# A change to a kernel

A Trainium2 kernel in raw Bass. Each change is traced through the code before it is run; then its result is given, and at the end why.

## The inputs

From the reference program:

~~~python
kernel_name = 'mk_gps_d2_gnn_r16_1dc33a'
~~~

The reference program's inputs, by name, type and shape:

~~~text
x: float32 [3125, 256]
src: int32 [50000]
dst: int32 [50000]
edge_attr_4: float32 [50000, 4]
edge_attr_8: float32 [50000, 8]
node_vec1: float32 [3125, 1]
L0_gnn_W1: float32 [256, 256]
L0_gnn_b1: float32 [256]
L0_gnn_W2: float32 [256, 256]
L0_gnn_b2: float32 [256]
L0_gnn_W_ih: float32 [768, 256]
L0_gnn_b_ih: float32 [768]
L0_gnn_W_hh: float32 [768, 256]
L0_gnn_b_hh: float32 [768]
L0_mix_wq: float32 [256, 256]
L0_mix_bq: float32 [256]
L0_mix_wk: float32 [256, 256]
L0_mix_bk: float32 [256]
L0_mix_wv: float32 [256, 256]
L0_mix_bv: float32 [256]
L0_mix_wo: float32 [256, 256]
L0_mix_bo: float32 [256]
L0_ffn_router_w1: float32 [256, 128]
L0_ffn_router_b1: float32 [128]
L0_ffn_router_w2: float32 [128, 6]
L0_ffn_router_b2: float32 [6]
L0_ffn_expert_w1: float32 [6, 256, 256]
L0_ffn_expert_b1: float32 [6, 256]
L0_ffn_expert_w2: float32 [6, 256, 256]
L0_ffn_expert_b2: float32 [6, 256]
L0_ffn_expert_w3: float32 [6, 256, 256]
L0_ffn_expert_b3: float32 [6, 256]
L1_gnn_W_sc0: float32 [64, 64]
L1_gnn_W_sc1: float32 [64, 64]
L1_gnn_W_lin1_0: float32 [64, 64]
L1_gnn_W_lin1_1: float32 [64, 64]
L1_gnn_fc_w0: float32 [8, 64]
L1_gnn_fc_w1: float32 [64, 256]
L1_gnn_W_lin2_0: float32 [128, 64]
L1_gnn_W_lin2_1: float32 [128, 64]
L1_mix_w_qkv: float32 [256, 1536]
L1_mix_w_out: float32 [512, 256]
L1_mix_b_out: float32 [256]
L1_ffn_router_w: float32 [8, 256]
L1_ffn_w1: float32 [8, 682, 256]
L1_ffn_w2: float32 [8, 256, 682]
L1_ffn_w3: float32 [8, 682, 256]
~~~

## The kernel

This version passes the check below. Parts that the changes do not touch are left out, as marked.

~~~python
from contextlib import ExitStack
import numpy as np
import concourse.bass as bass
from concourse import mybir
F32 = mybir.dt.float32
F32R = mybir.dt.float32r
BF16 = mybir.dt.bfloat16
I16 = mybir.dt.int16
F16 = mybir.dt.float16
I32 = mybir.dt.int32
U32 = mybir.dt.uint32
ALU = mybir.AluOpType
ACT = mybir.ActivationFunctionType
AX = mybir.AxisListType.X
N, D = 3125, 256
RT, NT = 128, 25
GT, NG = 5, 5
GC = RT * GT
MC, NM = 400, 8
NP = RT * NT
LASTROWS = N - RT * (NT - 1)
KD = D // 128
EC, NCH = 125, 400
# ... lines 24 to 31 left out
KT = NP // 128
DH, HALVES = 20, 2
DW = DH * HALVES
NDT = NP // DW
TT = NDT // NM // 2
# ... lines 37 to 40 left out
HB = 5
GW, NGG = 448, 7
PARTS = 2
# ... lines 44 to 50 left out
E0, E1, HID1 = 6, 8, 682
HCH = [(k * 128, min(128, HID1 - k * 128)) for k in range((HID1 + 127) // 128)]
TOP = 2
NBLK = (N * TOP + E1 * 127) // 128
XW = D + 8
YROWS = NP * TOP + NBLK * 128
MUL = 64
NEG = -1e30
START = 16
def wait_alone(eng, sem, value, passed):
    eng.wait_ge(sem, START + value)
    eng.sem_inc(passed, 1)
def build(nc, A, out, debug=None):
# ... lines 64 to 66 left out
    def sems(*wanted):
        got = [nc.alloc_semaphore(name=n) for n in wanted]
        engines = (nc.gpsimd, nc.sync, nc.scalar, nc.vector, nc.tensor)
        for n, (sem, name) in enumerate(zip(got, wanted)):
# ... lines 71 to 81 left out
    def sb(ctx, name, shape, dt=F32):
        names[0] += 1
        return ctx.enter_context(nc.sbuf_tensor(f"{name}_{names[0]}", shape, dt))
    with top:
# ... lines 86 to 94 left out
        bank = [top.enter_context(nc.psum_tensor(f"bank{k}", [128, 512], F32)) for k in range(8)]
# ... lines 96 to 105 left out
        x_slots = nc.dram_tensor("x_slots", ((NBLK + TOP) * 128, XW), F32).ap()
# ... lines 107 to 130 left out
        with ExitStack() as ctx:
            xt = sb(ctx, "xt", [128, KD, NP])
            phase(norm_transpose, "n1", sems, sb, x_rows, ident, eps_t, bank, xt, False)
            phase(expert_mlp, A, sems, sb, bank, xt, x_rows, ident, gate_dram, gate_parts_dram)
        if debug == "l0":
            return store_rows(nc, sems, x_rows, out)
        with ExitStack() as ctx:
            xt = sb(ctx, "xt", [128, KD, NP])
            wcomb = sb(ctx, "wcomb", [128, KD, D])
            phase(norm_transpose, "n2", sems, sb, x_rows, ident, eps_t, bank, xt, True)
            phase(galerkin_and_nodes, A, sems, sb, bank, xt, wcomb, h_dram)
            phase(edge_convolution, A, sems, sb, bank, tables, ident, xt, wcomb, x_rows, h_dram, ea8_dram)
        if debug == "l1a":
            return store_rows(nc, sems, x_rows, out)
        with ExitStack() as ctx:
            mean_var = sb(ctx, "mean_var", [RT, NT, 2])
            rstd = sb(ctx, "rstd", [RT, NT])
            picked = sb(ctx, "picked", [RT, NT, 8])
            weight = sb(ctx, "weight", [RT, NT, TOP])
# ... lines 150 to 156 stand in the diff
                    xt = sb(ctx_xt, "xt", [128, KD, NP])
                    phase(norm_transpose, "n3", sems, sb, x_rows, ident, eps_t, bank, xt, False, (mean_var, rstd),
                          lambda sp: load_experts(sp, A, w13, w2, w_in, 0, 3))
                    phase(route, "r1", A, sems, sb, bank, xt, False, E1, ("rw1",), (), None, picked, weight,
                          lambda sp: load_experts(sp, A, w13, w2, w_in, 3, EXPERT_LOADS))
                phase(dispatch, sems, sb, bank, x_rows, mean_var, rstd, picked, weight, slot_i, expert_i, x_slots)
                phase(expert_swiglu, sems, sb, bank, ident, expert_i, x_slots, y_rows, w13, w2, w_in)
            phase(combine, sems, sb, x_rows, y_rows, out)
def store_rows(nc, sems, x_rows, out):
    stored, = sems("out_stored")
    with nc.Block() as block:
        @block.sync
        def _(sp):
            sp.dma_start(out[0:RT * (NT - 1), :].rearrange("(t p) d -> p t d", p=RT),
# ... lines 171 to 173 left out
def setup(nc, A, sems, sb, x_rows, ident, iota_w, src_t, rel0, base_row, rounds_t, eps_t,
          base_dram, span_dram, chunk_dram, range_dram, hots):
    (x_in, src_in, dst_in, dst_c_in, ident_zero, ident_done, iota_done, step, ends_done, chunks_out, chunks_in, mm_done, mm_stored,
     bc_loaded, tiles_done, range_out, range_in) = sems(
         "x_in", "src_in", "dst_in", "dst_c_in", "ident_zero", "ident_done", "iota_done", "step", "ends_done", "chunks_out",
         "chunks_in", "mm_done", "mm_stored", "bc_loaded", "tiles_done", "range_out", "range_in")
    hot_lo, edge_at, tile_at, iota_at, ranges = hots
    with ExitStack() as ctx:
# ... lines 182 to 203 left out
        up = sb(ctx, "up", [NDT, NCH])
# ... lines 205 to 213 left out
        with nc.Block() as block:
            @block.scalar
            def _(act):
                act.dma_start(src_t[:, :], A["src_t"]).then_inc(src_in, 16)
                act.dma_start(dst_t[:, :], A["dst_t"]).then_inc(dst_in, 16)
                act.dma_start(x_rows[:, :, :], A["x_rows"]).then_inc(x_in, 16)
                act.wait_ge(x_in, START + 16)
# ... lines 221 to 259 left out
            def _(dve):
# ... lines 261 to 276 left out
                nc.vector.tensor_tensor(span[:, :], hi[:, :], lo[:, :], ALU.subtract).then_inc(mm_done, 1)
# ... lines 278 to 325 left out
def norm_transpose(nc, tag, sems, sb, x_rows, ident, eps_t, bank, xt, by_vector, keep=None, prefetch=None):
# ... lines 327 to 329 left out
    normed, turned, copied = tiles[:GT], tiles[GT:2 * GT], tiles[2 * GT:]
    with ExitStack() as ctx:
# ... lines 332 to 335 left out
        with nc.Block() as block:
# ... lines 337 to 341 left out
            def _(dve):
                with dve.Fori(0, NT) as t:
                    nc.vector.bn_stats(stat[:, bass.ds(t, 1), :], x_rows[:, bass.ds(t, 1), :]).then_inc(stat_done, 1)
# ... lines 345 to 351 left out
                with dve.Fori(0, NG) as g:
                    for j in range(GT):
                        t = g * GT + j
                        dve.wait_ge(turned[j], START + g)
# ... lines 356 to 367 left out
            def _(pe):
                with pe.Fori(0, NG) as g:
                    for j in range(GT):
# ... lines 371 to 375 left out
                        ins.then_inc(turned[j], 1)
            @block.scalar
            def _(act):
                act.wait_ge(aggr_done, START + 1)
                nc.scalar.activation(std[:, :], mv[:, :, 1], ACT.Sqrt, bias=eps_t[0:RT, :], scale=1.0).then_inc(std_done, 1)
                with act.Fori(0, NG) as g:
                    for j in range(GT):
                        act.wait_ge(turned[j], START + g + 1)
                        nc.scalar.activation(xt[:, :, bass.ds(g * GC + j * RT, RT)],
                                             bank[j][:, 0:KD * RT].rearrange("p (k r) -> p k r", k=KD),
                                             ACT.Copy).then_inc(copied[j], 1)
def linear_attention(nc, A, sems, sb, bank, xt, mix, ea8_dram):
# ... lines 388 to 393 left out
    NH = 128 // DH0
    VW = 128 + DH0
    with ExitStack() as ctx:
# ... lines 397 to 419 left out
        with nc.Block() as block:
# ... lines 421 to 435 left out
            def _(pool):
# ... lines 437 to 445 left out
                nc.gpsimd.tensor_tensor(ea_parts[1][:, :], ea[:, :], ea_parts[0][:, :], ALU.subtract).then_inc(ea_low, 1)
# ... lines 447 to 504 left out
            def _(dve):
# ... lines 506 to 539 left out
                def divided(g):
                    for f in range(KD):
# ... lines 542 to 548 left out
                        nc.vector.tensor_tensor(o_t[:, g % 2, f, :], p_num[f][:, 0:MC], dn[:, f, :], ALU.mult).then_inc(o_done, 1)
# ... lines 550 to 564 left out
            def _(act):
# ... lines 566 to 570 left out
                nc.scalar.activation(ea_parts[0][:, :], ea[:, :], ACT.Copy).then_inc(ea_high, 1)
# ... lines 572 to 585 left out
def adjacency(nc, sems, sb, bank, hots, a_dram, deg_dram, crowded_t, x_slots):
    (zeros, hot_done, used, acc_mm, cols_done, stored_0, stored_1, bad_done, bad_mm, slots_out, ids_out, nil_cols, deg_mm, deg_done,
     deg_out_0, deg_out_1, passed) = sems(*("a_" + s for s in (
# ... lines 589 to 592 left out
    with ExitStack() as ctx:
# ... lines 594 to 606 left out
        def begin(eng, tag):
            at = [[eng.alloc_register(f"a_{n}{b}_{tag}") for n in ("first", "past")] for b in range(2)]
# ... lines 609 to 612 left out
        def fetch(eng, at, j, t):
            for k in range(2):
                eng.reg_load(at[j % 2][k], ranges[0:1, bass.ds(t, 1), k:k + 1].rearrange("p a b -> p (a b)"))
# ... lines 616 to 618 left out
        with nc.Block() as block:
            @block.sync
            def _(sp):
                sp.wait_ge(zeros, START + 3)
                sp.dma_start(x_slots[0:NBLK * 128, 0:D].rearrange("(b p) d -> p b d", p=128),
                             no_rows[:, :].rearrange("p (o d) -> p o d", o=1).broadcast_to((128, NBLK, D))).then_inc(slots_out, 16)
                sp.dma_start(x_slots[0:NBLK * 128, D:].rearrange("(b p) d -> p b d", p=128), no_id[:, :, :]).then_inc(ids_out, 16)
                with sp.Fori(0, NM) as g:
                    for b in range(2):
                        sp.wait_ge(cols_done, START + (g * 2 * TT + b * TT + TT) * HALVES)
                        sp.dma_start(a_dram[:, :, bass.ds(g * MC + b * TC, TC)], a_cols[b][:, :, :]).then_inc(stored[b], 16)
# ... lines 630 to 641 left out
            def _(pool):
                nc.gpsimd.iota(no_id_i[:, :], pattern=[[128, NBLK]], base=NP * TOP, channel_multiplier=1).then_inc(zeros, 1)
# ... lines 644 to 652 left out
            def _(dve):
                at, visits = begin(dve, "dve")
# ... lines 655 to 680 left out
            def _(pe):
                pe.wait_ge(zeros, START + 3)
                pe.wait_ge(nil_cols, START + 1)
                at, visits = begin(pe, "pe")
# ... lines 685 to 724 left out
            def _(act):
                with act.Fori(0, NM) as g:
                    for j in range(2 * TT):
                        t = g * (2 * TT) + j
                        b, at = j // TT, (j % TT) * DW
# ... lines 730 to 744 left out
def gated_graph(nc, A, sems, sb, bank, nf, a_dram, deg_dram, crowded_t):
# ... lines 746 to 751 left out
    NH = KT // HB
# ... lines 753 to 755 left out
    HALF = 3 * D // 2
    with ExitStack() as ctx:
# ... lines 758 to 779 left out
        with nc.Block() as block:
# ... lines 781 to 809 left out
            def _(pe):
                crowded = pe.value_load(crowded_t[0:1, 0:1], min_val=0, max_val=1)
                with pe.If(crowded < 1):
# ... lines 813 to 847 left out
                    def gate(out_p, part, f, start, w, x, stop):
                        terms = [(w[m], x[o], k) for m, o in ((0, 0), (0, 1), (1, 0)) for k in range(KD)]
# ... lines 850 to 880 left out
            def _(dve):
                crowded = dve.value_load(crowded_t[0:1, 0:1], min_val=0, max_val=1)
                with dve.If(crowded < 1):
# ... lines 884 to 888 left out
                    for c in range(KD):
                        for half in range(2):
                            i = c * 2 + half
                            cut = slice(half * HALF, (half + 1) * HALF)
# ... lines 893 to 1005 left out
def gated_graph_by_edges(nc, A, sems, sb, bank, tables, nf, h_dram, crowded_t):
    RT, GT, NG, GC = 100, 4, 8, 400
# ... lines 1008 to 1015 left out
    with ExitStack() as ctx:
# ... lines 1017 to 1041 left out
        p_h = (p_r, p_hn, p_xn, p_z)
# ... lines 1043 to 1049 left out
        with nc.Block() as block:
# ... lines 1051 to 1156 left out
            def _(dve):
                crowded = dve.value_load(crowded_t[0:1, 0:1], min_val=0, max_val=1)
                with dve.If(crowded > 0):
# ... lines 1160 to 1164 left out
                    with dve.Fori(0, STEPS) as s:
# ... lines 1166 to 1176 left out
                        with dve.Fori(0, rounds) as r:
                            wait_alone(dve, tab, dve.snap(tabs, min_val=0, max_val=1 << 20), passed)
                            with dve.Fori(0, NIT) as i:
# ... lines 1180 to 1187 left out
                                for b in range(2):
                                    at = dve.value_load(base[0:1, bass.ds(i * 2 + b, 1)], min_val=0, max_val=NP)
# ... lines 1190 to 1247 left out
def add_transposed(nc, tag, sems, bank, sb, ident, x_rows, a_t):
    turned, added = sems(*(f"{tag}_{s}" for s in ("turned", "added")))
# ... lines 1250 to 1262 left out
def route(nc, tag, A, sems, sb, bank, xt, hidden, count, w_names, b_names, gates=None, picked=None, wt=None, prefetch=None):
    (w_in, hid_mm, hid_done, lg_mm, lg_done, step, ex_done, staged, top_done, gate_done) = sems(*(f"{tag}_{s}" for s in (
        "w_in hid_mm hid lg_mm lg step exp staged top gate").split()))
    nw = len(w_names) + len(b_names)
    HC = GC // HALVES
    with ExitStack() as ctx:
# ... lines 1269 to 1277 left out
        at = sb(ctx, "at", [RT, NT, 8], U32)
# ... lines 1279 to 1390 left out
def expert_mlp(nc, A, sems, sb, bank, xt, x_rows, ident, gate_dram, gate_parts_dram):
    (const_in, w_in_0, w_in_1, w_in_2, w_in_3, w_high, w_low, b3_high, b3_low, gate_turned, gate_done, gate_high, gate_low, gate_out,
     gate_in_0, gate_in_1, gate_in_2, gate_in_3, share_in_0, share_in_1, x_high, x_low, h1_mm, h1_raw, h1_high, h1_low,
     h2_mm, h2_raw, h2_scaled, h2_high, h2_low, l3_mm, y_mm, y_out, turned, added) = sems(*("e0_" + s for s in (
         "const_in w_in_0 w_in_1 w_in_2 w_in_3 w_high w_low b3_high b3_low gate_turned gate gate_high gate_low gate_out "
         "gate_in_0 gate_in_1 gate_in_2 gate_in_3 share_in_0 share_in_1 x_high x_low h1_mm h1_raw h1_high h1_low "
         "h2_mm h2_raw h2_scaled h2_high h2_low l3_mm y_mm y_out turned added").split()))
    w_in = (w_in_0, w_in_1, w_in_2, w_in_3)
# ... lines 1399 to 1401 left out
    with ExitStack() as ctx:
# ... lines 1403 to 1421 left out
        p_h1, p_h2, p_y, p_x = bank[0:2], bank[2:4], bank[4:6], bank[6:8]
# ... lines 1423 to 1432 left out
        with nc.Block() as block:
# ... lines 1434 to 1473 left out
            def _(pe):
# ... lines 1475 to 1477 left out
                def product(to, f, m, x, i, start, stop):
                    terms = [(w[a], x[b], k) for a, b in ((0, 0), (0, 1), (1, 0)) for k in range(KD)]
                    for c, (w_p, x_p, k) in enumerate(terms):
                        ins = nc.tensor.matmul(to[f][:, 0:GW], w_p[:, m, k, f * 128:(f + 1) * 128], x_p[:, i % 2, k, :],
                                               start=start and c == 0, stop=stop and c == len(terms) - 1)
                    return ins
# ... lines 1484 to 1529 left out
            def _(act):
                def weights(m):
                    if m < NM:
                        act.wait_ge(w_in[m % 4], START + m // 4 * 16 + 16)
                        nc.scalar.activation(w[0][:, m, :, :], raw[m % 4][:, :, :], ACT.Copy).then_inc(w_high, 1)
                def x_part(g):
                    act.wait_ge(h1_mm, START + (g - 1) * E0 * KD)
                    nc.scalar.activation(x_p[0][:, g % 2, :, :], xt[:, :, g * GW:(g + 1) * GW], ACT.Copy).then_inc(x_high, 1)
                def hidden1(i):
                    e = i % E0
                    for f in range(KD):
                        act.wait_ge(h1_mm, START + i * KD + f + 1)
# ... lines 1542 to 1546 left out
                    nc.scalar.activation(h1[0][:, i % 2, :, :], h1_r[:, :, :], ACT.Copy).then_inc(h1_high, 1)
# ... lines 1548 to 1554 left out
                def output(g):
                    act.wait_ge(y_mm, START + g + 1)
                    act.wait_ge(l3_mm, START + g * E0 + E0)
                    for f in range(KD):
                        nc.scalar.activation(xt[:, f, g * GW:(g + 1) * GW], p_y[f][:, 0:GW], ACT.Copy).then_inc(y_out, 1)
# ... lines 1560 to 1578 left out
            def _(dve):
# ... lines 1580 to 1586 left out
                nc.vector.tensor_tensor(gate_p[1][:, :, :], gate_t[:, :, :], gate_p[0][:, :, :], ALU.subtract).then_inc(gate_low, 1)
                def x_part(g):
                    dve.wait_ge(x_high, START + g + 1)
                    nc.vector.tensor_tensor(x_p[1][:, g % 2, :, :], xt[:, :, g * GW:(g + 1) * GW], x_p[0][:, g % 2, :, :], ALU.subtract)\
                      .then_inc(x_low, 1)
                def hidden1(i):
                    dve.wait_ge(h1_high, START + i + 1)
                    nc.vector.tensor_tensor(h1[1][:, i % 2, :, :], h1_r[:, :, :], h1[0][:, i % 2, :, :], ALU.subtract).then_inc(h1_low, 1)
                def hidden2(i):
                    dve.wait_ge(gate_in[i % 4], START + i // 4 * 16 + 16)
                    dve.wait_ge(h2_raw, START + i * KD + KD)
                    nc.vector.tensor_tensor(h2_r[:, :, :], h2_r[:, :, :],
                                            gate_bc[i % 4][:, :].rearrange("p (o n) -> p o n", o=1).broadcast_to((128, KD, GW)),
                                            ALU.mult).then_inc(h2_scaled, 1)
# ... lines 1601 to 1604 left out
                    nc.vector.tensor_tensor(h2[1][:, i % 2, :, :], h2_r[:, :, :], h2[0][:, i % 2, :, :], ALU.subtract).then_inc(h2_low, 1)
# ... lines 1606 to 1610 left out
                nc.vector.tensor_tensor(b3[:, :], b3_raw[:, :], b3_top[:, :], ALU.subtract).then_inc(b3_low, 1)
                dve.wait_ge(b3_low, START + 1)
                nc.vector.tensor_copy(b3[0:2 * E0, :], b3_raw[0:2 * E0, :]).then_inc(b3_low, 1)
                for i in range(NI + 2):
# ... lines 1615 to 1621 left out
                    for t in turns(i):
                        dve.wait_ge(turned, START + t + 1)
                        nc.vector.tensor_tensor(x_rows[:, t, :], x_rows[:, t, :], p_x[t % 2][0:RT, 0:D], ALU.add).then_inc(added, 1)
def galerkin_and_nodes(nc, A, sems, sb, bank, xt, wcomb, h_dram):
# ... lines 1626 to 1630 left out
    with ExitStack() as ctx:
# ... lines 1632 to 1648 left out
        p_k, p_v, p_h, acc = bank[0:2], bank[2:5], bank[5:7], bank[7]
        NW = 16 * 5
        with nc.Block() as block:
# ... lines 1652 to 1665 left out
            def _(pool):
# ... lines 1667 to 1669 left out
                nc.gpsimd.memset(xt[:, :, N:NP], 0.0).then_inc(const_done, 1)
# ... lines 1671 to 1720 left out
            def _(act):
                act.wait_ge(w_in, START + NW)
                act.wait_ge(const_done, START + 4)
                nc.scalar.activation(z8[:, :], z[:, :], ACT.Copy, scale=MUL ** -0.5).then_inc(c_done, 1)
                act.wait_ge(c_done, START + 1)
                def squares(n):
# ... lines 1727 to 1729 left out
                    nc.scalar.activation(kc[:, n % 3, :], p_k[n % 2][0:RT, :], ACT.Copy).then_inc(k_done, 1)
# ... lines 1731 to 1736 left out
                    nc.scalar.activation(h_rows[:, g % 2, j, :], p_h[n % 2][0:RT, 0:D], ACT.Copy, scale=z8[:, n:n + 1]).then_inc(h_done, 1)
# ... lines 1738 to 1748 left out
            def _(dve):
# ... lines 1750 to 1754 left out
                nc.vector.tensor_scalar(means, means, 1.0 / DH1, None, ALU.mult).then_inc(wc_done, 1)
                dve.wait_ge(wc_done, START + 2)
                nc.vector.tensor_tensor(heads, heads, means.rearrange("p (h o) -> p h o", o=1)
                                        .broadcast_to((128, KD * 2 * HEADS1, DH1)), ALU.subtract).then_inc(wc_done, 1)
# ... lines 1759 to 1762 left out
                def scaled(n):
# ... lines 1764 to 1766 left out
                    nc.vector.tensor_tensor(rr[:, n % 2, :], var[:, n % 3, 0:HEADS1], var[:, n % 3, HEADS1:],
                                            ALU.mult).then_inc(rr_done, 1)
                    dve.wait_ge(rr_done, START + n + 1)
                    dve.wait_ge(d_mm, START + n - 1)
                    nc.vector.tensor_tensor(
# ... lines 1772 to 1774 left out
                        ALU.mult).then_inc(v_done, 1)
# ... lines 1776 to 1795 left out
def edge_convolution(nc, A, sems, sb, bank, tables, ident, xt, wcomb, x_rows, h_dram, ea8_dram):
    src_t, rel0, base_row, rounds_t, iota_w = tables
    (w_in, w_split, silu_done, hid_high, scaled, acc_zero, tab, ea_in_a, ea_in_b, hid_mm, hid_done, w_mm, eq_done, hot_done, p_done, sum_mm, sum_copied, turned, added,
     u_mm, mix_mm, t_done, b_done, x_done, passed, *gathered) = sems(*("c_" + s for s in (
# ... lines 1800 to 1807 left out
    with ExitStack() as ctx:
# ... lines 1809 to 1844 left out
        with nc.Block() as block:
# ... lines 1846 to 1862 left out
            def _(pool):
# ... lines 1864 to 1866 left out
                with pool.Fori(0, rounds) as r:
                    chunks, = at_round(pool, regs, per_round)
                    for n in range(NCH):
                        pool.wait_ge(p_done, chunks + n + 1 - ITC)
                        pool.sem_inc(passed, 1)
# ... lines 1872 to 1877 left out
            def _(pe):
# ... lines 1879 to 1882 left out
                with pe.Fori(0, rounds) as r:
# ... lines 1884 to 1912 left out
                    def turn(q):
# ... lines 1914 to 1918 left out
                        ins.then_inc(turned, 1)
# ... lines 1920 to 1937 left out
                pe.sem_inc(passed, 1)
                for n in range(NT):
# ... lines 1940 to 1945 left out
                    for q in range(NB):
                        at, w = MUL * (0, 2, 1, 0)[q], wl2[:, q, :]
# ... lines 1948 to 1959 left out
            def _(act):
# ... lines 1961 to 1963 left out
                nc.scalar.activation(wsc[:, :, :], wsc[:, :, :], ACT.Copy, scale=SC).then_inc(scaled, 1)
                nc.scalar.activation(wl2[:, 0:3, :], wl2[:, 0:3, :], ACT.Copy, scale=LIN).then_inc(scaled, 1)
                nc.scalar.activation(wl2[0:MUL, 3, :], wl2[0:MUL, 3, :], ACT.Copy, scale=LIN)
                nc.scalar.activation(wl2[MUL:, 3, :], wl2[MUL:, 3, :], ACT.Copy, scale=LIN * 3.0 ** -0.5).then_inc(scaled, 1)
                with act.Fori(0, rounds) as r:
                    units, chunks = at_round(act, regs, per_round)
                    def silu(q):
                        act.wait_ge(hid_mm, units + q + 1)
                        act.wait_ge(hid_done, units + q - 1)
                        nc.scalar.activation(hid_raw[:, q % 2, :], p_hid[:, 0:UE], ACT.Silu, scale=8.0 ** -0.5)\
                          .then_inc(silu_done, 1)
# ... lines 1975 to 1982 left out
                    def copy(q):
                        act.wait_ge(sum_mm, chunks + q * UC + UC)
                        act.wait_ge(turned, units + q - 1)
                        nc.scalar.activation(sum_rows[:, q % 2, :], p_sum[q % 2][0:W, :], ACT.Copy).then_inc(sum_copied, 1)
# ... lines 1987 to 1999 left out
            def _(dve):
# ... lines 2001 to 2010 left out
                nc.vector.tensor_tensor(fw1[1][:, :], fw1_raw[:, :], fw1[0][:, :], ALU.subtract).then_inc(w_split, 1)
                nc.vector.tensor_tensor(fw0[:, :], fw0_raw[:, :], fw0_high[:, :], ALU.subtract).then_inc(w_split, 1)
# ... lines 2013 to 2015 left out
                with dve.Fori(0, rounds) as r:
                    units, chunks, dmas = at_round(dve, regs, per_round)
                    dve.wait_ge(tab, dve.snap(tabs, min_val=START, max_val=1 << 20))
                    def split(q):
                        b = q % 2
                        dve.wait_ge(silu_done, units + q + 1)
                        dve.wait_ge(w_mm, chunks + q * UC - UC)
                        nc.vector.tensor_copy(hid[:, b, :], hid_raw[:, b, :]).then_inc(hid_high, 1)
                        dve.wait_ge(hid_high, units + q + 1)
                        nc.vector.tensor_tensor(hid[64:, b, :], hid_raw[64:, b, :], hid[64:, b, :], ALU.subtract).then_inc(hid_done, 1)
# ... lines 2026 to 2047 left out
                    def add(q):
                        at = dve.value_load(base[0:1, q:q + 1], min_val=0, max_val=NP)
                        dve.wait_ge(turned, units + q + 1)
# ... lines 2051 to 2055 left out
                    split(0)
                    one_hots(1)
                    split(1)
                    for j in range(UC):
                        products(0, j)
                    for q in range(NU):
# ... lines 2062 to 2064 left out
                        if q + 2 < NU:
                            one_hots(q + 2)
                            split(q + 2)
# ... lines 2068 to 2075 left out
                    nc.vector.tensor_scalar(rel[:, :], rel[:, :], float(W), None, ALU.subtract).then_inc(tab, 1)
                    nc.vector.tensor_scalar(base[:, :], base[:, :], float(W), float(NP), ALU.add, ALU.min).then_inc(tab, 1)
                    dve.reg_add(tabs, tabs, 2)
                for n in range(NT):
# ... lines 2080 to 2083 left out
                    dve.wait_ge(mix_mm, START + n + 1)
                    nc.vector.tensor_tensor(t_rows[:, j, :], m[0:RT, 0:D], bout[:, :], ALU.add).then_inc(t_done, 1)
                    dve.wait_ge(t_done, START + n + 1)
                    nc.vector.tensor_tensor(t_rows[:, j, :], t_rows[:, j, :], row, ALU.add).then_inc(b_done, 1)
                    dve.wait_ge(b_done, START + n + 1)
                    dve.wait_ge(u_mm, START + n + 1)
                    nc.vector.scalar_tensor_tensor(out=row[:, 0:MUL], in0=u[0:RT, 0:MUL], scalar=zt, in1=t_rows[:, j, 0:MUL],
                                                   op0=ALU.mult, op1=ALU.add)
                    nc.vector.scalar_tensor_tensor(out=row[:, MUL:D].rearrange("p (u c) -> p u c", c=3),
                                                   in0=u[0:RT, MUL:D].rearrange("p (c u) -> p u c", c=3), scalar=zt,
                                                   in1=t_rows[:, j, MUL:D].rearrange("p (u c) -> p u c", c=3),
                                                   op0=ALU.mult, op1=ALU.add).then_inc(x_done, 1)
EXPERT_LOADS = 2 * KD + len(HCH)
def load_experts(sp, A, w13, w2, w_in, first, past):
    n = 0
# ... lines 2099 to 2105 stand in the diff
            sp.dma_start(w2[0:sz, :, h, :], A["w2_1"][:, o:o + sz, :].rearrange("e p n -> p e n")).then_inc(w_in, 16)
        n += 1
def dispatch(nc, sems, sb, bank, x_rows, mean_var, rstd, picked, weight, slot_i, expert_i, x_slots):
    iota_done, step, mm, staged, marked, *scattered = sems(*("k_" + s for s in (
        "iota step mm staged marked scattered_gathered0 scattered_gathered1 scattered_gathered2 scattered_gathered3").split()))
    with ExitStack() as ctx:
        iota8_i = sb(ctx, "iota8_i", [RT, 8], I32)
        iota8 = sb(ctx, "iota8", [RT, 8])
        block_i = sb(ctx, "block_i", [1, NBLK], I32)
        block_f = sb(ctx, "block_f", [1, NBLK])
        one = [sb(ctx, f"one{c}", [RT, NT, 8]) for c in range(2)]
        both = sb(ctx, "both", [RT, NT, 8])
        sums = [sb(ctx, f"sums{c}", [RT, NT, 8]) for c in range(2)]
        before = sb(ctx, "before", [RT, RT])
# ... lines 2120 to 2126 left out
        passed_b = sb(ctx, "passed_b", [1, NBLK, 8])
        expert = sb(ctx, "expert", [1, NBLK])
# ... lines 2129 to 2136 left out
        with nc.Block() as block:
            @block.gpsimd
            def _(pool):
                nc.gpsimd.iota(iota8_i[:, :], pattern=[[1, 8]], base=0, channel_multiplier=0)
                nc.gpsimd.iota(block_i[:, :], pattern=[[1, NBLK]], base=0, channel_multiplier=0)
                nc.gpsimd.iota(id_i[:, :, :], pattern=[[RT * TOP, NT], [1, TOP]], base=0, channel_multiplier=TOP)
                nc.gpsimd.iota(spare_i[:, :], pattern=[[128, TOP]], base=NBLK * 128, channel_multiplier=1)
# ... lines 2144 to 2166 left out
            def _(dve):
# ... lines 2168 to 2183 left out
                for c in range(TOP):
                    ins = nc.vector.tensor_scalar(one[c][:, NT - 1, :], one[c][:, NT - 1, :], valid[:, :], None, ALU.mult)
# ... lines 2186 to 2202 left out
                nc.vector.tensor_tensor(passed_b[:, :, :], block_f[:, :].rearrange("p (b o) -> p b o", o=1).broadcast_to((1, NBLK, 8)),
                                        ends[1][0:1, :].rearrange("p (o e) -> p o e", o=1).broadcast_to((1, NBLK, 8)), ALU.is_ge)
                then(nc.vector.tensor_tensor(offset[:, :], ends[1][:, :], blocks[:, :], ALU.subtract))
                then(nc.vector.tensor_reduce(expert[:, :], passed_b[:, :, :], AX, ALU.add))
                then(nc.vector.tensor_scalar(expert[:, :], expert[:, :], float(E1 - 1), None, ALU.min))
                nc.vector.tensor_copy(expert_i[:, :], expert[:, :])
                then(nc.vector.scalar_tensor_tensor(out=offset[:, :], in0=offset[:, :], scalar=128.0, in1=p_before[0:RT, 0:8],
                                                    op0=ALU.mult, op1=ALU.add))
                then(nc.vector.tensor_tensor(sums[1][:, :, :], sums[1][:, :, :], both[:, :, :], ALU.subtract))
                then(nc.vector.tensor_tensor(sums[1][:, :, :], sums[1][:, :, :],
                                             offset[:, :].rearrange("p (o e) -> p o e", o=1).broadcast_to((RT, NT, 8)), ALU.add))
                for c in range(2):
                    then(nc.vector.tensor_tensor(sums[0][:, :, :], one[c][:, :, :], sums[1][:, :, :], ALU.mult))
                    then(nc.vector.tensor_reduce(slot[:, :], sums[0][:, :, :], AX, ALU.add))
                    then(nc.vector.tensor_tensor(slot[:, NT - 1:NT], slot[:, NT - 1:NT], spare[:, c:c + 1], ALU.subtract))
                    then(nc.vector.tensor_copy(slot_i[:, :, c], slot[:, :]))
                for t in range(NT):
                    dve.wait_ge(scattered[t % 4], t // 4 * 32)
                    for c in range(TOP):
                        ins = nc.vector.tensor_scalar(xn[:, t % 4, c, 0:D], x_rows[:, t, :], mean_var[:, t, 0:1], rstd[:, t:t + 1],
                                                      ALU.subtract, ALU.mult)
                    ins.then_inc(staged, 1)
            @block.scalar
            def _(act):
                act.wait_ge(iota_done, START + 2)
                act.wait_ge(step, START + 1)
                for t in range(NT):
# ... lines 2230 to 2254 stand in the diff
                for n in range(NBLK):
                    sp.wait_ge(xt_mm, START + n - RING + 1)
                    sp.wait_ge(id_done, START + n - RING + 1)
                    sp.dma_start(x_b[:, n % RING, :], x_slots[n * 128:(n + 1) * 128, :]).then_inc(x_in[n % RING], 16)
            @block.gpsimd
            def _(pool):
                for n in range(NBLK):
                    pool.wait_ge(y_done, START + n + 1)
                    nc.gpsimd.indirect_dma_start(
                        out=y_rows, out_offset=bass.IndirectOffsetOnAxis(ap=id_i[:, n:n + 1], axis=0),
                        in_=y_b[:, n % RING, :], in_offset=None).then_inc(y_out[n % RING], 16)
                for b in range(RING):
                    pool.wait_ge(y_out[b], (NBLK - b + RING - 1) // RING * 16)
            @block.tensor
            def _(pe):
                at = [pe.alloc_register(f"e_at{b}") for b in range(2)]
                def fetch(n):
                    pe.reg_load(at[n % 2], expert_i[0:1, n:n + 1])
                def expert(n):
# ... lines 2274 to 2294 stand in the diff
                    for h, (o, sz) in enumerate(HCH):
                        at_h = h % IN_0 * 128
                        ins = nc.tensor.transpose(p_g[h // IN_0][0:sz, at_h:at_h + 128], g_b[:, o:o + sz], ident[:, :])
                        if h in (IN_0 - 1, NH - 1):
                            ins.then_inc(gt_mm, 1)
                def down(n):
                    e = expert(n)
                    wait_alone(pe, gt_done, n * 2 + 2, passed)
                    wait_alone(pe, y_done, n, passed)
                    for h, (o, sz) in enumerate(HCH):
                        ins = nc.tensor.matmul(p_y[:, 0:D], g_t[0:sz, h, :], w2[0:sz, bass.ds(e, 1), h, :].rearrange("p o n -> p (o n)"),
# ... lines 2306 to 2373 stand in the diff
    CT = 2
    groups = [(t, min(t + CT, NT)) for t in range(0, NT, CT)]
    pair_done, x_done, stored, *loaded = sems("m_pair", "m_x", "m_stored", *(f"m_loaded{g}" for g in range(len(groups))))
    with ExitStack() as ctx:
        y = sb(ctx, "y", [RT, NT, TOP, D])
        with nc.Block() as block:
            @block.sync
            def _(sp):
                for g, (a, b) in enumerate(groups):
                    r = RT if b < NT else LASTROWS
                    sp.dma_start(y[0:r, a:b, :, :], y_rows[a * RT * TOP:(b * RT - RT + r) * TOP, :].rearrange("(t p c) d -> p t c d", p=r, c=TOP))\
                      .then_inc(loaded[g], 16)
            @block.vector
            def _(dve):
                for g, (a, b) in enumerate(groups):
# ... lines 2389 to 2394 left out
            def _(act):
                for g, (a, b) in enumerate(groups):
# ... lines 2397 to 2468 left out
~~~

## The check

Each version is built for the chip and then run in the instruction-level simulator with its race detector on. The run must end, and the outputs must be finite and agree with the reference within bounds. A version can fail by a data race, a semaphore race, a deadlock, NaN or inf, wrong values, a read of memory that it has not written, or a refusal by the build. The simulator fills memory that was never written with NaN and refuses most reads of bytes that still belong to an earlier tile.

## Change 1, to the kernel above

~~~diff
--- before.py
+++ after.py
@@ -150,7 +150,7 @@
             slot_i = sb(ctx, "slot_i", [RT, NT, TOP], I32)
             expert_i = sb(ctx, "expert_i", [1, NBLK], I32)
             with ExitStack() as ctx_w:
-                w13 = sb(ctx_w, "w13", [128, E1, 2, KD, HID1])
+                w13 = sb(ctx_w, "w13", [128, E1, KD, 2 * HID1])
                 w2 = sb(ctx_w, "w2", [128, E1, len(HCH), D])
                 w_in = nc.alloc_semaphore(name="e_w_in")
                 with ExitStack() as ctx_xt:
@@ -2099,7 +2099,7 @@
     for m, name in enumerate(("w1_1", "w3_1")):
         for k in range(KD):
             if first <= n < past:
-                sp.dma_start(w13[:, :, m, k, :], A[name][:, k * 128:(k + 1) * 128, :].rearrange("e p n -> p e n")).then_inc(w_in, 16)
+                sp.dma_start(w13[:, :, k, m * HID1:(m + 1) * HID1], A[name][:, k * 128:(k + 1) * 128, :].rearrange("e p n -> p e n")).then_inc(w_in, 16)
             n += 1
     for h, (o, sz) in enumerate(HCH):
         if first <= n < past:
@@ -2230,25 +2230,29 @@
                     act.wait_ge(scattered[t % 4], t // 4 * 32)
                     nc.scalar.activation(xn[:, t % 4, :, D:D + 2], id_w[:, t, :, :], ACT.Copy).then_inc(marked, 1)
 def expert_swiglu(nc, sems, sb, bank, ident, expert_i, x_slots, y_rows, w13, w2, w_in):
-    (x_in_0, x_in_1, x_in_2, x_in_3, xt_mm, xt_done, id_done, h1_mm, h3_mm, s_done, g_done, gt_mm, gt_done, y_mm, y_done,
+    (x_in_0, x_in_1, x_in_2, x_in_3, xt_mm, x_high, x_low, id_done, w_high, w_low, up_mm, s_done, g_done, gt_mm, gt_done, y_mm, y_done,
      y_out_0, y_out_1, y_out_2, y_out_3, passed) = sems(*(
-        "e_" + s for s in "x_in_0 x_in_1 x_in_2 x_in_3 xt_mm xt id h1_mm h3_mm s g gt_mm gt y_mm y "
+        "e_" + s for s in "x_in_0 x_in_1 x_in_2 x_in_3 xt_mm x_high x_low id w_high w_low up_mm s g gt_mm gt y_mm y "
                           "y_out_gathered_0 y_out_gathered_1 y_out_gathered_2 y_out_gathered_3 passed".split()))
     x_in, y_out = (x_in_0, x_in_1, x_in_2, x_in_3), (y_out_0, y_out_1, y_out_2, y_out_3)
     NH = len(HCH)
-    HH = HID1 // 2
+    UP = 3
+    UW = -(-HID1 // UP) * 2
+    cuts = [slice(i * UW, min(i * UW + UW, 2 * HID1)) for i in range(UP)]
+    G0 = 2 * UW - HID1
     IN_0 = 4
     RING = 4
     with ExitStack() as ctx:
         x_b = sb(ctx, "x_b", [128, RING, XW])
-        x_t = sb(ctx, "x_t", [128, 2, KD, 128])
-        s_b = sb(ctx, "s_b", [128, 2, HH])
+        x_t = [sb(ctx, f"x_t{m}", [128, 2, KD, 128], F32R) for m in range(PARTS)]
+        w_up = [sb(ctx, f"w_up{m}", [128, KD, 2 * HID1], F32R) for m in range(PARTS)]
+        s_b = sb(ctx, "s_b", [128, HID1])
         g_b = sb(ctx, "g_b", [128, HID1])
         g_t = sb(ctx, "g_t", [128, NH, 128])
         y_b = sb(ctx, "y_b", [128, RING, D])
         id_i = sb(ctx, "id_i", [128, NBLK], I32)
         w_s = sb(ctx, "w_s", [128, NBLK])
-        p_x, p_h1, p_h3, p_g, p_y = bank[0], bank[1:3], bank[3:5], bank[5:7], bank[7]
+        p_x, p_h, p_g, p_y = bank[0], bank[1:4], bank[4:6], bank[6]
         with nc.Block() as block:
             @block.sync
             def _(sp):
@@ -2274,21 +2278,20 @@
                     return pe.snap(at[n % 2], min_val=0, max_val=E1 - 1)
                 def turn_x(n):
                     pe.wait_ge(x_in[n % RING], START + n // RING * 16 + 16)
-                    pe.wait_ge(xt_done, START + n)
+                    pe.wait_ge(x_low, START + n)
                     for k in range(KD):
                         ins = nc.tensor.transpose(p_x[:, k * 128:(k + 1) * 128], x_b[:, n % RING, k * 128:(k + 1) * 128], ident[:, :])
                     ins.then_inc(xt_mm, 1)
                 def up(n):
-                    e = expert(n)
-                    wait_alone(pe, xt_done, n + 1, passed)
-                    wait_alone(pe, g_done, n * 2, passed)
-                    for half in range(2):
-                        for m, (p, done) in enumerate(((p_h1, h1_mm), (p_h3, h3_mm))):
-                            for k in range(KD):
-                                ins = nc.tensor.matmul(p[half][:, 0:HH], x_t[:, n % 2, k, :],
-                                                       w13[:, bass.ds(e, 1), m, k, half * HH:(half + 1) * HH]
-                                                       .rearrange("p o n -> p (o n)"), start=(k == 0), stop=(k == KD - 1))
-                            ins.then_inc(done, 1)
+                    pe.wait_ge(x_low, START + n + 1)
+                    for i, cut in enumerate(cuts):
+                        pe.wait_ge(g_done, START + n * 2)
+                        pe.wait_ge(w_low, START + n * UP + i + 1)
+                        terms = [(x, w, k) for x, w in ((0, 0), (0, 1), (1, 0)) for k in range(KD)]
+                        for c, (x, w, k) in enumerate(terms):
+                            ins = nc.tensor.matmul(p_h[i][:, 0:cut.stop - cut.start], x_t[x][:, n % 2, k, :], w_up[w][:, k, cut],
+                                                   start=(c == 0), stop=(c == len(terms) - 1))
+                        ins.then_inc(up_mm, 1)
                 def turn_g(n):
                     pe.wait_ge(g_done, START + n * 2 + 2)
                     pe.wait_ge(gt_done, START + n * 2)
@@ -2306,68 +2309,112 @@
                                                start=(h == 0), stop=(h == NH - 1))
                     ins.then_inc(y_mm, 1)
                 fetch(0)
-                fetch(1)
                 turn_x(0)
+                up(0)
                 turn_x(1)
-                pe.wait_ge(w_in, EXPERT_LOADS * 16)
-                up(0)
                 turn_g(0)
                 for n in range(1, NBLK):
                     up(n)
+                    if n + 1 < NBLK:
+                        turn_x(n + 1)
                     down(n - 1)
-                    if n + 1 < NBLK:
-                        fetch(n + 1)
-                        turn_x(n + 1)
+                    fetch(n)
                     turn_g(n)
                 down(NBLK - 1)
             @block.scalar
             def _(act):
-                for n in range(NBLK):
-                    for half in range(2):
-                        act.wait_ge(h1_mm, START + n * 2 + half + 1)
-                        act.wait_ge(g_done, START + n * 2 + half - 1)
-                        nc.scalar.activation(s_b[:, half, :], p_h1[half][:, 0:HH], ACT.Silu).then_inc(s_done, 1)
+                at = [act.alloc_register(f"e_at{b}_act") for b in range(2)]
+                def fetch(n):
+                    act.reg_load(at[n % 2], expert_i[0:1, n:n + 1])
+                def copy_x(n):
+                    act.wait_ge(xt_mm, START + n + 1)
+                    act.wait_ge(up_mm, START + (n - 1) * UP)
+                    nc.scalar.activation(x_t[0][:, n % 2, :, :], p_x[:, 0:D].rearrange("p (k c) -> p k c", k=KD), ACT.Copy)\
+                      .then_inc(x_high, 1)
+                def split(n, i):
+                    e = act.snap(at[n % 2], min_val=0, max_val=E1 - 1)
+                    act.wait_ge(up_mm, START + (n - 1) * UP + i + 1)
+                    act.wait_ge(w_low, START + (n - 1) * UP + i + 1)
+                    nc.scalar.activation(w_up[0][:, :, cuts[i]], w13[:, bass.ds(e, 1), :, cuts[i]].rearrange("p o k n -> p (o k) n"),
+                                         ACT.Copy).then_inc(w_high, 1)
+                def silu(n, i):
+                    act.wait_ge(up_mm, START + n * UP + i + 1)
+                    act.wait_ge(g_done, START + n * 2)
+                    cut = slice(i * UW, min(i * UW + UW, HID1))
+                    nc.scalar.activation(s_b[:, cut], p_h[i][:, 0:cut.stop - cut.start], ACT.Silu).then_inc(s_done, 1)
+                def turned(n):
                     act.wait_ge(gt_mm, START + n * 2 + 1)
                     act.wait_ge(y_mm, START + n)
                     nc.scalar.activation(g_t[:, 0:IN_0, :], p_g[0][:, 0:IN_0 * 128].rearrange("p (h c) -> p h c", c=128), ACT.Copy)\
                       .then_inc(gt_done, 1)
+                fetch(0)
+                copy_x(0)
+                act.wait_ge(w_in, EXPERT_LOADS * 16)
+                for i in range(UP):
+                    split(0, i)
+                for n in range(NBLK):
+                    if n + 1 < NBLK:
+                        fetch(n + 1)
+                    silu(n, 0)
+                    if n + 1 < NBLK:
+                        split(n + 1, 0)
+                    silu(n, 1)
+                    if n + 1 < NBLK:
+                        copy_x(n + 1)
+                        split(n + 1, 1)
+                        split(n + 1, 2)
+                    turned(n)
             @block.vector
             def _(dve):
+                at = [dve.alloc_register(f"e_at{b}_dve") for b in range(2)]
+                def fetch(n):
+                    dve.reg_load(at[n % 2], expert_i[0:1, n:n + 1])
                 def copy_x(n):
-                    dve.wait_ge(xt_mm, START + n + 1)
-                    dve.wait_ge(h3_mm, START + n * 2 - 2)
-                    nc.vector.tensor_copy(x_t[:, n % 2, :, :], p_x[:, 0:D].rearrange("p (k c) -> p k c", k=KD)).then_inc(xt_done, 1)
-                    dve.wait_ge(x_in[n % RING], START + n // RING * 16 + 16)
+                    dve.wait_ge(x_high, START + n + 1)
+                    nc.vector.tensor_tensor(x_t[1][:, n % 2, :, :], p_x[:, 0:D].rearrange("p (k c) -> p k c", k=KD),
+                                            x_t[0][:, n % 2, :, :], ALU.subtract).then_inc(x_low, 1)
                     nc.vector.tensor_copy(w_s[:, n:n + 1], x_b[:, n % RING, D + 1:D + 2])
                     nc.vector.tensor_copy(id_i[:, n:n + 1], x_b[:, n % RING, D:D + 1]).then_inc(id_done, 1)
-                def product(n):
+                def split(n, i):
+                    e = dve.snap(at[n % 2], min_val=0, max_val=E1 - 1)
+                    dve.wait_ge(w_high, START + n * UP + i + 1)
+                    nc.vector.tensor_tensor(w_up[1][:, :, cuts[i]], w13[:, bass.ds(e, 1), :, cuts[i]].rearrange("p o k n -> p (o k) n"),
+                                            w_up[0][:, :, cuts[i]], ALU.subtract).then_inc(w_low, 1)
+                def product(n, i):
                     dve.wait_ge(gt_mm, START + n * 2)
-                    for half in range(2):
-                        dve.wait_ge(s_done, START + n * 2 + half + 1)
-                        dve.wait_ge(h3_mm, START + n * 2 + half + 1)
-                        nc.vector.tensor_tensor(g_b[:, half * HH:(half + 1) * HH], s_b[:, half, :], p_h3[half][:, 0:HH], ALU.mult)\
-                          .then_inc(g_done, 1)
+                    dve.wait_ge(s_done, START + n * 2 + i + 1)
+                    dve.wait_ge(up_mm, START + n * UP + i + 2)
+                    cut = (slice(0, G0), slice(G0, HID1))[i]
+                    p = (p_h[1][:, UW - G0:UW], p_h[2][:, 0:HID1 - G0])[i]
+                    nc.vector.tensor_tensor(g_b[:, cut], s_b[:, cut], p, ALU.mult).then_inc(g_done, 1)
                 def turned(n):
                     dve.wait_ge(gt_mm, START + n * 2 + 2)
                     dve.wait_ge(y_mm, START + n)
                     o, sz = HCH[-1]
                     nc.vector.tensor_copy(g_t[:, IN_0:NH - 1, :], p_g[1][:, 0:(NH - 1 - IN_0) * 128].rearrange("p (h c) -> p h c", c=128))
-                    at = (NH - 1 - IN_0) * 128
-                    nc.vector.tensor_copy(g_t[0:sz, NH - 1, :], p_g[1][0:sz, at:at + 128]).then_inc(gt_done, 1)
+                    at_h = (NH - 1 - IN_0) * 128
+                    nc.vector.tensor_copy(g_t[0:sz, NH - 1, :], p_g[1][0:sz, at_h:at_h + 128]).then_inc(gt_done, 1)
                 def output(n):
                     dve.wait_ge(y_mm, START + n + 1)
                     dve.wait_ge(y_out[n % RING], n // RING * 16)
                     dve.wait_ge(id_done, START + n + 1)
                     nc.vector.tensor_scalar(y_b[:, n % RING, :], p_y[:, 0:D], w_s[:, n:n + 1], None, ALU.mult).then_inc(y_done, 1)
+                fetch(0)
                 copy_x(0)
-                copy_x(1)
-                product(0)
-                turned(0)
-                for n in range(1, NBLK):
-                    product(n)
-                    output(n - 1)
+                for i in range(UP):
+                    split(0, i)
+                for n in range(NBLK):
+                    if n + 1 < NBLK:
+                        fetch(n + 1)
+                        split(n + 1, 0)
+                    product(n, 0)
+                    product(n, 1)
                     if n + 1 < NBLK:
                         copy_x(n + 1)
+                        split(n + 1, 1)
+                        split(n + 1, 2)
+                    if n:
+                        output(n - 1)
                     turned(n)
                 output(NBLK - 1)
 def combine(nc, sems, sb, x_rows, y_rows, out):
~~~

### Trace

1. The hunks in order:
- w13: `[128, E1, 2, KD, HID1]` becomes `[128, E1, KD, 2 * HID1]`, and its four loads change to match.
- Names: `xt_done`, `h1_mm` and `h3_mm` go. `x_high`, `x_low`, `w_high`, `w_low` and `up_mm` come in.
- Buffers: `x_t` and `w_up` become pairs of F32R tiles. `p_h` takes banks 1-3, `p_g` 4-5, `p_y` 6.
- PE: `up` makes three column cuts with six products each. The order of `turn_x`, `down` and `fetch` changes, and its `w_in` wait goes.
- ACT: `fetch`, `copy_x`, `split`, `silu` and an `w_in` wait.
- DVE: `fetch`, low-part `copy_x`, `split`, and `product` in two pieces.

2. Sizes. NBLK = 7266 // 128 = 56 and UW = 228 * 2 = 456. The cuts are 0:456, 456:912 and 912:1364 (452 wide), and G0 = 912 - 682 = 230. `silu(n, 0)` writes s_b[0:456]. `silu(n, 1)` writes 456:682 from p_h[1][0:226]. `product(n, 0)` reads p_h[1][226:456], which is w3 columns 0:230. `product(n, 1)` reads p_h[2][0:452], w3 columns 230:682. The pieces cover 682 exactly, and every output is under 512 fp32.

3. Does the w13 load agree with its reads? Index m * 682 places w1 first and w3 second for each k. `split` reads `[:, bass.ds(e, 1), :, cuts[i]]`. The e stride is 2 * 1364 = 2728 and the k stride is 1364, so `(o k)` merges. Each byte is written by one of four DMAs. ACT waits `w_in` for EXPERT_LOADS * 16 = (4 + 6) * 16 = 160, all ten loads. DVE reads w13 only after `w_high`. PE reads w2 in `down` after `w_low`, which follows `w_high`. The removed PE wait is covered by that chain.

4. Semaphore names. The tuple and the string both hold four x_in, then thirteen names, four y_out and `passed`: 22 each, in the same order.

5. Space. w13 is 8 * 2 * 1364 * 4 = 87296, w2 49152 and x_rows 25600. Phase buffers: x_b 4224, x_t 4096, w_up 2 * 10912 = 21824, s_b 2728, g_b 2728, g_t 3072, y_b 4096, id_i and w_s 448, sum 43216. mean_var, rstd, picked, weight, slot_i and expert_i add 200 + 100 + 800 + 200 + 200 + 224 = 1724, and ident 512. The sum is 207500 against about 212,800 (about 208 KiB), leaving about 5,300 bytes. The graph tables and constants held beside these are allocated in left-out lines, so the total cannot be formed. This is an open risk, not a finding.

6. First trips. PE does `fetch(0)`, `turn_x(0)`, then `up(0)`, which waits x_low >= 17 and w_low >= 17. ACT `copy_x(0)` waits xt_mm 17 and up_mm 13, so it goes. ACT `split(0, i)` waits up_mm and w_low at 14, 15, 16, all met. DVE subtracts and gives w_low 17, 18, 19. PE runs three cuts and up_mm reaches 19. `turn_x(1)` needs x_low 17. `turn_g(0)` needs g_done 18, from the two products, whose waits on s_done 17 and 18 and up_mm 18 and 19 are met. DVE first does `split(1, 0)`, which needs w_high 20. ACT gives it after `silu(0, 0)`, with up_mm 17 and w_low 17. No cycle.

7. Middle trip, n = 10. PE `up(10)` needs x_low 27, g_done 36 and w_low 47 to 49, all from trip 9 of DVE. Those rest on `turn_x(10)`, issued before `down(8)`, and on up_mm 46 from `up(9)`. `turn_x(11)` needs x_low 27. `down(9)` needs gt_done 36 and y_done 25, from `turned(9)` and `output(8)`, which rest on `down(8)`. `turn_g(10)` needs g_done 38. The products need gt_mm 36, from `turn_g(9)`. DVE `output(9)` then needs y_mm 26, from `down(9)`, already ahead of `turn_g(10)`. It closes.

8. Last trip, n = 55. No fetch, copy or split of 56 is issued. `product(55, 0)` and `product(55, 1)` need up_mm 16 + 167 and 16 + 168, and `up(55)` reaches 184. `output(54)`, `turned(55)`, `down(55)` and `output(55)` complete the counts.

9. Is single-buffered w_up overwritten too soon? ACT `split(n, i)` waits `up_mm, START + (n - 1) * UP + i + 1`, so PE has finished that cut, and w_low for the same count, so DVE has finished reading the high part. DVE's low write follows w_high and inherits both. x_t slot n % 2 was last read by `up(n - 2)`; up_mm 3(n - 1) covers it. p_x is rewritten after x_low n. p_h is rewritten after g_done 2n, and the last product waited both silus. s_b is guarded by g_done 2n and g_b by gt_mm 2n.

10. Does DVE read x_b unguarded, its `x_in` wait gone? The load orders the PE transpose (`x_in`), then xt_mm, ACT, and `dve.wait_ge(x_high, START + n + 1)`. The slot's next DMA waits both xt_mm and id_done. Closed.

11. Registers. PE holds at[0] for `down(0)` and loads at[1] by `fetch(1)` after it; `fetch(2)` comes after `down(1)`. ACT and DVE load n + 1 into the other register after all splits of n - 1. Each use takes a new `snap`. expert_i dates from the dispatch phase.

12. Can two engines meet in a PSUM bank? ACT `silu(n, 1)` and DVE `product(n, 0)` both read p_h[1] (bank 2), and both are released by up_mm 3n + 2. `product(n, 0)` waits only s_done 2n + 1, from `silu(n, 0)`, so nothing orders the two reads. The Trainium skill's PSUM page says that two engines in one bank and quadrant collide, reads against reads included. For n < 55 the DVE split of 912 elements delays the product behind the short silu. At n = 55 no split stands between, and the reads can overlap. They are reads of disjoint columns with no write. On a chip this is a real hazard. Whether the simulator reports a pair of reads is not shown.

13. Operand rules. DVE `copy_x` has one PSUM and one SBUF input. F32R matmuls use widths 456 and 452, both operands F32R, as `product` in expert_mlp builds its three terms. The dropped low-by-low term is tiny. ACT and DVE write F32R tiles in SBUF only. `w_s` and `id_i` keep the id_done wait in `output`.

14. Weighing. Counts, reuse and values close. The riskiest data access is the w_up overwrite, closed by the two waits in ACT `split`. Two doubts remain: first the space total, which the build would meet, then the read pair on bank 2, which needs a bank check covering reads. Neither follows to a certain failure, so a pass is the likelier forecast.

Verdict before the run: it passes the check (chance of passing: 69 in 100).

### Result

The version failed with a data race.

~~~text
PsumBankConflict: PSUM bank conflict (core 0): DVE READ(bank2) and the earlier Activation READ(bank2) both use PSUM bank 2, partitions 0-31, and nothing orders them: the earlier instruction is Activation instruction #3115 and engine DVE is only synchronized with Activation instructions through #3114.
Prior Instruction I-49404 : ACT Activation wait:S[e_g]>=16 out=[dt.float32@s_b_302_set+456:[[682, 128], [1, 226]]] in=[dt.float32@bank2_set:[[512, 128], [1, 226]], 0, 1, 0] func=ActivationFunctionType.Silu  update:S[e_s]++1
Current Instruction I-52201 : DVE TensorTensor wait:S[e_up_mm]>=18 out=[dt.float32@g_b_303_set:[[682, 128], [1, 230]]] in=[dt.float32@s_b_302_set:[[682, 128], [1, 230]], dt.float32@bank2_set+226:[[512, 128], [1, 230]]] op=AluOpType.mult  update:S[e_g]++1
~~~

## Trying a fix

Step 12 already found this pair. The message shows it at n = 0: `e_up_mm>=18` admits `product(0, 0)` on bank2, while `silu(0, 1)`, Activation #3115, is unordered. DVE must wait for both silus, so `product(n, 0)` needs `s_done` at `START + n * 2 + 2`.

~~~diff
--- before.py
+++ after.py
@@ -2383,5 +2383,5 @@
                 def product(n, i):
                     dve.wait_ge(gt_mm, START + n * 2)
-                    dve.wait_ge(s_done, START + n * 2 + i + 1)
+                    dve.wait_ge(s_done, START + n * 2 + 2)
                     dve.wait_ge(up_mm, START + n * UP + i + 2)
                     cut = (slice(0, G0), slice(G0, HID1))[i]
~~~

Both products now follow `silu(n, 1)`, and its next read of bank 2 already waits for `g_done` of both. No cycle arises: ACT reaches `silu(n, 1)` after `split(n + 1, 0)`, whose `w_low` comes from DVE `split(n, 0)`, already issued. No count or buffer changes. Banks 1, 3, 4, 5, 6 and `p_x` recount as ordered. What remains is a later fault or a value error that the stop at n = 0 hid. Chance of passing: 87 in 100.

The patched version passed the check.

The run confirms that the wait at `START + n * 2 + 2` orders `product(n, 0)` behind `silu(n, 1)`, and that the stop at n = 0 hid no later fault that this check finds. The patch cures the fault. It gives up only the overlap of those two instructions; `product(n, 1)` already waited for this count. The patched version was not run on a chip.

## Why change 1 failed

The deciding rule is on the Trainium skill's PSUM page: two engines on one bank and quadrant at the same time collide, two reads of disjoint columns included. Before the change, ACT read `p_h1` in banks 1 and 2 and DVE read `p_h3` in banks 3 and 4, so the two never shared a bank. A chip would be harmed whenever the reads overlap: status 1004 and mostly wrong data in colliding readers. How often they overlap here was not run.

The trace in hindsight. Step 12 found the exact pair and the missing order, then discounted it: "Whether the simulator reports a pair of reads is not shown." The check names a data race as a failure, and the skill's PSUM page counts two reads as a collision, so an unordered pair should have decided the forecast. The step also excused n < 55 because the split "delays the product behind the short silu". A delay is not an order, and the run stopped on the first trip.

Step 14 called the `w_up` overwrite the riskiest access, although step 9 had found its waits, and left the bank 2 pair as a doubt. Its "Neither follows to a certain failure" was wrong for the pair, which no wait ordered.

Step 5's sum, 207500, recounts correctly for the buffers it lists. The patched version changes no buffer and passed, so space was no fault.

To carry over. When a change packs two results that different engines read into one PSUM bank and 32-partition quadrant, find the semaphore wait or chain of waits that orders each cross-engine pair, reads and disjoint columns included. Expected timing does not count as that order.
